# A change to a kernel

A Trainium2 kernel in raw Bass. Each change is traced through the code before it is run; then its result is given, and at the end why.

## The inputs

From the reference program:

~~~python
kernel_name = 'mk_dlrm_tower_d1_rec_r8_42eb0e'
~~~

The reference program's inputs, by name, type and shape:

~~~text
dense_ctx: float32 [512, 16]
ids: int32 [512, 39]
tbl_0: float32 [125000, 16]
tbl_1: float32 [12500, 16]
tbl_2: float32 [1250, 16]
tbl_3: float32 [1000, 16]
tbl_4: float32 [1250, 16]
tbl_5: float32 [1000, 16]
tbl_6: float32 [125000, 16]
tbl_7: float32 [1250, 16]
tbl_8: float32 [1250, 16]
tbl_9: float32 [125000, 16]
tbl_10: float32 [125000, 16]
tbl_11: float32 [12500, 16]
tbl_12: float32 [1250, 16]
tbl_13: float32 [125000, 16]
tbl_14: float32 [1000, 16]
tbl_15: float32 [125000, 16]
tbl_16: float32 [1250, 16]
tbl_17: float32 [1000, 16]
tbl_18: float32 [1250, 16]
tbl_19: float32 [1250, 16]
tbl_20: float32 [1000, 16]
tbl_21: float32 [1250, 16]
tbl_22: float32 [1000, 16]
tbl_23: float32 [125000, 16]
tbl_24: float32 [125000, 16]
tbl_25: float32 [1250, 16]
tbl_26: float32 [1250, 16]
tbl_27: float32 [125000, 16]
tbl_28: float32 [1000, 16]
tbl_29: float32 [125000, 16]
tbl_30: float32 [1250, 16]
tbl_31: float32 [1000, 16]
tbl_32: float32 [1250, 16]
tbl_33: float32 [1000, 16]
tbl_34: float32 [1250, 16]
tbl_35: float32 [125000, 16]
tbl_36: float32 [125000, 16]
tbl_37: float32 [1250, 16]
tbl_38: float32 [1250, 16]
W_top1: float32 [272, 512]
b_top1: float32 [512]
W_top2: float32 [512, 256]
b_top2: float32 [256]
W_top3: float32 [256, 1]
L0_rec_W0: float32 [1, 1521, 128]
L0_rec_W1: float32 [1, 4992, 128]
~~~

## The kernel

This version passes the check below. Parts that the changes do not touch are left out, as marked.

~~~python
from contextlib import ExitStack
import concourse.bass as bass
from concourse import mybir
F32 = mybir.dt.float32
BF16 = mybir.dt.bfloat16
F16 = mybir.dt.float16
F32R = mybir.dt.float32r
I32 = mybir.dt.int32
U8 = mybir.dt.uint8
ACT = mybir.ActivationFunctionType
ALU = mybir.AluOpType
B, M, D = 512, 39, 16
H = 128
CH = 128
NCH = B // CH
BB = 32
NB = CH // BB
GB = 8
NG = BB // GB
COLS = BB * D
P3 = 3 * M
PAIRS = M * (M + 1) // 2
NT = -(-PAIRS // 128)
FULL = NT - 1
LEFT = PAIRS - 128 * FULL
ROWS = [128] * FULL + [96]
DVE_ROUNDS = (1, 3, 5)
ACT_TO = [n - sum(m < n for m in DVE_ROUNDS) for n in range(NT + 1)]
DVE_TO = [n - ACT_TO[n] for n in range(NT + 1)]
LAG = 2
LAG1 = 4
LATE = (1, 3)
END = 32
G_AT = (3, 6)
MO = M + 1
QB = GB // 2
QC = MO * QB
HALF = D * QB
XBUFS = 3
K = NCH * NB
TILES = NT * K
RING = 4
RING2 = 8
HOT = 5
LATER = 4
DENSE, F1, F2 = 16, 512, 256
M1, M2 = F1 // 128, F2 // 128
SP = 125
VOCAB = [125000, 12500, 1250, 1000, 1250, 1000, 125000, 1250, 1250, 125000, 125000, 12500, 1250, 125000, 1000, 125000,
         1250, 1000, 1250, 1250, 1000, 1250, 1000, 125000, 125000, 1250, 1250, 125000, 1000, 125000, 1250, 1000, 1250,
         1000, 1250, 125000, 125000, 1250, 1250]
ORDER = [f for v in (1250, 1000) for f in range(M) if VOCAB[f] == v] + [f for f in range(M) if VOCAB[f] > 1250]
SETS = [(0, 8, 10), (8, 8, 10), (16, 9, 8)]
PAIRS_OF = [rows // 2 for _, _, rows in SETS]
E = 3 * 16
NS = 25
LOOKED = (3, 1, 1, 0)
PIECES = ((0, 16), (16, NS), (NS, M))
ACT_FIELDS = 5
def build_tower(nc, ids, tables, pair_w_a, pair_w_b, touches, select, w1, w_top1, w_dense, b_top1, w_top2, b_top2, w_top3,
                dense_t, ident_b, ident_f, own_row, ident_h, row_ids, small_tables, y):
    with ExitStack() as ctx:
        def sb(name, shape, dt=F32):
            return ctx.enter_context(nc.sbuf_tensor(name, shape, dt))
        def bank(name):
            return ctx.enter_context(nc.psum_tensor(name, [128, 512], F32))
        def sem(name):
            return ctx.enter_context(nc.semaphore(name))
        ids_sb = sb("ids_sb", [128, NCH * M], I32)
        pair_w = sb("pair_w", [128, NT, H])
        pair_w_hi = sb("pair_w_hi", [128, NT, H], F32R)
        pair_w_lo = sb("pair_w_lo", [128, FULL, H], F32R)
# ... lines 73 to 77 left out
        later_hot = sb("later_hot", [SP, HOT, LATER, CH], BF16)
# ... lines 79 to 89 left out
        idf = sb("idf", [128, 128])
# ... lines 91 to 96 left out
        with ExitStack() as early:
            def sb_early(name, shape, dt=F32):
                return early.enter_context(nc.sbuf_tensor(name, shape, dt))
# ... lines 100 to 114 left out
        x1h = sb("x1h", [H, COLS])
        x1_t = sb("x1_t", [128, NG * H])
        z2 = sb("z2", [128, CH])
        h1 = sb("h1", [128, M1, CH])
        h2 = sb("h2", [128, M2, CH])
        y_sb = sb("y_sb", [1, B])
        w1_sb = sb("w1_sb", [128, M, H])
        pair_bank = [bank("pair_bank0"), bank("pair_bank1")]
        turn_bank = bank("turn_bank")
        x1_bank = bank("x1_bank")
        x1_turn_bank = bank("x1_turn_bank")
        g_bank = [bank("g_bank0"), bank("g_bank1")]
        misc_bank = bank("misc_bank")
        h1_banks = ([turn_bank] * M1, [pair_bank[0], pair_bank[1], x1_bank, misc_bank])
        h2_banks = ([turn_bank] * M2, [turn_bank, g_bank[0]])
        y_bank = (turn_bank, g_bank[1])
        dense_bank = [x1_bank, x1_turn_bank, g_bank[0], g_bank[1]]
        id_bank = [turn_bank, x1_bank, g_bank[1], misc_bank]
        later_id_bank = [g_bank[0], x1_turn_bank]
        look_bank = [(pair_bank[0], pair_bank[1]), (g_bank[0], turn_bank), (x1_bank, g_bank[1])]
        ids_in = sem("ids_in")
        pair_w_in = sem("pair_w_in")
        row_id_in = sem("row_id_in")
        eye_in = sem("eye_in")
        ids_halved = sem("ids_halved")
        half_ok = sem("half_ok")
# ... lines 141 to 148 left out
        looked_ok = sem("looked_ok")
        picked = sem("picked")
# ... lines 151 to 171 left out
        sq_done = sem("sq_done")
# ... lines 173 to 182 left out
        xblk_done = sem("xblk_done")
# ... lines 184 to 188 left out
        x1_kept = sem("x1_kept")
        x1_turned = sem("x1_turned")
        x1_done = sem("x1_done")
# ... lines 192 to 203 left out
        def wait(eng, s, value):
            if value > 0:
                eng.wait_ge(s, value)
        def upper(ap):
            return ap.bitcast(BF16).rearrange("p (n two) -> p n two", two=2)[:, :, 1]
        def by_d(ap):
            return ap.rearrange("p (i d) -> p d i", d=D)
        def low_bytes(ap):
            return ap.rearrange("p f r d -> p (f r d)").bitcast(U8).rearrange(
                "p (n d four) -> p n four d", d=D, four=4)[:, :, 0:2, :]
        def pieces(c):
            return c + len(PIECES) + sum(late <= c for late in LATE)
        def wait_whole(eng, c, f1):
            if LOOKED[c]:
                eng.wait_ge(words_done, lookups(c) if c or f1 == M else sum(f + w <= f1 for f, w, _ in SETS))
            if c in LATE:
                eng.wait_ge(gathered[c], 16 * (END - first_gathered(c)))
                if f1 == M:
                    eng.wait_ge(gathered_end[c], 16 * (M - END))
            elif f1 == M:
                eng.wait_ge(gathered[c], gathers(c))
        def piece(c, f1):
            return [end for _, end in PIECES].index(f1) + 1 if c == 0 else pieces(c) - (f1 < M)
        def rows_before(n):
            return sum(PAIRS_OF[:n])
        def halved(bank):
            return bank[0:SP, :].bitcast(F16)
        def bank_fields(n):
            w = SETS[n][1]
            m = -(-w // 2)
            return (look_bank[n][0], 0, m), (look_bank[n][1], m, w - m)
        def looked_rows(bank, fields, row):
            return bank[:, 0:fields * 2 * E].rearrange("b (f r e) -> b f r e", r=2, e=E)[:, :, row, :]
        def picks(c, part):
            return len(SETS) + 2 * (c - 1) + part + 1
        def first_gathered(c):
            return (0, 8, 16, NS)[LOOKED[c]]
        def lookups(c):
            return sum(LOOKED[:c + 1])
        def gathers(c):
            return 16 * (M - first_gathered(c))
        def block_rows(k):
            return x3[:, k // NB % 2, k % NB * NG * 2:(k % NB + 1) * NG * 2, :, :].rearrange("p g d b -> p (g d b)")
        def hi(n):
            return prod_hi[0:ROWS[n % NT], n % RING2, :]
        def lo(n):
            return prod_lo[:, n % RING2, :] if n % NT < FULL else prod_hi[32:64, n % RING2, :]
        def g_cols(k, pair, half):
            b0 = (k % NB) * BB + pair * 2 * GB
            return g_sb[:, k // NB % 2, :, b0:b0 + 2 * GB].rearrange("p i (g h b) -> p i g h b", g=2, b=QB)[:, :, :, half, :]
        def g_out(k, pair, half):
            if k == K - 1 and pair == 1:
                return x1_turn_bank[:, 0:2 * QC] if half else turn_bank[:, 512 - 2 * QC:512]
            return g_bank[half][:, 0:2 * QC]
        def g_bank_cols(k, pair, half):
            return g_out(k, pair, half).rearrange("p (g b i) -> p i g b", g=2, b=QB)
        def x1_halves(k):
            return (slice(0, COLS // 2), slice(COLS // 2, COLS)) if k == K - 1 else (slice(0, COLS),)
        block = ctx.enter_context(nc.Block())
# ... lines 263 to 309 left out
        def _(pe):
            def turn(c, half, to):
                pe.wait_ge(split_first_done, pieces(c))
                pe.wait_ge(split_mid, pieces(c))
                pe.wait_ge(split_done, pieces(c))
                out = to[0:P3, :].bitcast(BF16).rearrange("p (d b) -> p d b", b=CH)
                for d in range(D // 2):
                    mm = pe.transpose(out[:, d, :], parts[:, half * D // 2 + d, :, :].rearrange("b q i -> b (q i)"),
                                      idb[:, :])
                mm.then_inc(turned, 1)
            def select_pair(n):
                k, t = divmod(n, NT)
                if n % (NT * NB) == 0:
                    pe.wait_ge(x3_a, k // NB + 1)
                    pe.wait_ge(x3_b, k // NB + 1)
                wait(pe, sq_done, n - 1)
                pe.matmul(pair_bank[n % 2][0:ROWS[t], :], sel[:, t, 0:ROWS[t]], block_rows(k),
                          start=True, stop=True).then_inc(pair_sel, 1)
            def turn_x(k):
                wait(pe, xblk_done, k)
                pe.wait_ge(x3_b, k // NB + 1)
                for g in range(NG):
                    mm = pe.matmul(misc_bank[:, g * MO:g * MO + M], block_rows(k)[:, g * H:(g + 1) * H],
                                   sel[:, 0, 0:M], start=True, stop=True)
                mm.then_inc(xt_done, 1)
            def layer1(n):
                k, t = divmod(n, NT)
                pe.wait_ge(lo_done, n + 1)
                if t == 0:
                    wait(pe, x1_kept, k)
                p = slice(0, ROWS[t])
                mm = pe.matmul(x1_bank[:, :], pair_w_hi[p, t, :], hi(n), start=(t == 0), stop=(t == FULL))
                if t < FULL:
                    pe.matmul(x1_bank[:, :], pair_w_hi[p, t, :], lo(n), start=False, stop=False)
                    mm = pe.matmul(x1_bank[:, :], pair_w_lo[p, t, :], hi(n), start=False, stop=False)
                mm.then_inc(l1_done, 1)
            def turn_x1(k):
                pe.wait_ge(x1_kept, k + 1)
                wait(pe, x1_done, k)
                c, j = divmod(k, NB)
                if j < 2 and c + 1 < NCH and LOOKED[c + 1]:
                    pe.wait_ge(picked, picks(c + 1, j))
                for g in range(NG):
                    if k == K - 1 and g == NG // 2:
                        pe.wait_ge(x1_kept, K + 1)
                    mm = pe.transpose(x1_turn_bank[:, g * H:(g + 1) * H], x1h[:, g * 128:(g + 1) * 128], idf[:, :])
                mm.then_inc(x1_turned, 1)
            def contract_d(k, pair):
                if k == 0:
                    pe.wait_ge(dense_act, 2)
                if pair == 0:
                    pe.wait_ge(x1_done, k + 1)
                    pe.wait_ge(xblk_done, k + 1)
                if k == K - 1 and pair == 1:
                    pe.wait_ge(x1_done, K + 1)
                    pe.wait_ge(y_kept, NCH - 1)
                else:
                    wait(pe, g_act, 2 * k + pair)
                    wait(pe, g_dve, 2 * k + pair)
                for at in range(2):
                    g = 2 * pair + at
                    for half in range(2):
                        rows = slice(half * HALF, (half + 1) * HALF)
                        mm = pe.matmul(g_out(k, pair, half)[:, at * QC:(at + 1) * QC], x1_t[rows, g * H:(g + 1) * H],
                                       xblk[rows, k % XBUFS, g, :, :].rearrange("p b i -> p (b i)"), start=True, stop=True)
                mm.then_inc(g_mm, 1)
            def look_up_later(c, part, r0, r1):
                for r in range(r0, r1):
                    at = HOT * (2 * (c - 1) + part) + r
                    pe.wait_ge(later_hot_done, at + 1)
                    for f in range(LATER):
                        rows = tab_parts0[:, LATER * part + f, 2 * r:2 * r + 2, :, :]
                        mm = pe.matmul(x1_turn_bank[:, f * 2 * E:(f + 1) * 2 * E], later_hot[:, r, f, :],
                                       rows.rearrange("p r q d -> p (r q d)"), start=(r == 0 and f == 0),
                                       stop=(r == HOT - 1 and f == LATER - 1))
                    mm.then_inc(later_row, 1)
            def layer2(c, i0, i1):
                if i0 == 0:
                    pe.wait_ge(g_act, 2 * NB * (c + 1))
                    pe.wait_ge(g_dve, 2 * NB * (c + 1))
                    wait(pe, y_kept, c)
                for i in range(i0, i1):
                    mm = pe.matmul(turn_bank[:, 0:CH], w1_sb[:, i, :], g_sb[:, c % 2, i, :], start=(i == 0), stop=(i == M - 1))
                if i1 == M:
                    mm.then_inc(z2_mm, 1)
            def columns(banks, m):
                return banks[m][:, m * CH:(m + 1) * CH]
            def h1_part(c, m, part, last=False):
                cols = slice(m * 128, (m + 1) * 128)
                w, rows = ((wtd[:, cols], dense_sb[:, c * CH:(c + 1) * CH]), (wt1[:, 0, cols], g_sb[:, c % 2, M, :]),
                           (wt1[:, 1, cols], z2[:, :]))[part]
                return pe.matmul(columns(h1_banks[last], m), w, rows, start=(part == (not last)), stop=(part == 2))
            def dense_part(m):
                pe.matmul(dense_bank[m][:, 0:B - CH], wtd[:, m * 128:(m + 1) * 128], dense_sb[:, 0:B - CH], start=True,
                          stop=True).then_inc(dense_mm, 1)
            def mlp1(c):
                pe.wait_ge(z2_done, c + 1)
                for m in range(M1):
                    for part in (1, 2):
                        mm = h1_part(c, m, part)
                    mm.then_inc(h1_mm, 1)
            def last_mlp1():
                for m in range(M1):
                    h1_part(NCH - 1, m, 1, True)
                pe.wait_ge(z2_done, NCH)
                for m in range(M1):
                    h1_part(NCH - 1, m, 2, True).then_inc(h1_mm, 1)
            def mlp2(c, last=False):
                if not last:
                    pe.wait_ge(h1_done, M1 * (c + 1))
                for m in range(M2):
                    for q in range(M1):
                        if last and m == 0:
                            pe.wait_ge(h1_done, M1 * c + q + 1)
                        mm = pe.matmul(columns(h2_banks[last], m), wt2[:, q, m * 128:(m + 1) * 128], h1[:, q, :],
                                       start=(q == 0), stop=(q == M1 - 1))
                    mm.then_inc(h2_mm, 1)
            def mlp3(c, last=False):
                if not last:
                    pe.wait_ge(h2_done, M2 * (c + 1))
                for q in range(M2):
                    if last:
                        pe.wait_ge(h2_done, M2 * c + q + 1)
                    mm = pe.matmul(y_bank[last][0:1, 0:CH], wt3[:, q:q + 1], h2[:, q, :], start=(q == 0),
                                   stop=(q == M2 - 1))
                mm.then_inc(y_mm, 1)
            def step(n):
                c, j, t = n // (NT * NB), n // NT % NB, n % NT
                m = n - LAG1
                k, u = divmod(m, NT)
                late = c in LATE and j == 0
                if late and t == 0:
                    layer1(m)
                    layer1(m + 1)
                    pe.wait_ge(sq_done, n - 1)
                    turn(c, 0, pair_bank[n % 2])
                    pe.wait_ge(xblk_done, n // NT)
                    turn(c, 1, misc_bank)
                    layer1(m + 2)
                if n < TILES:
                    select_pair(n)
                if m >= 0 and (not late or t >= LAG1):
                    layer1(m)
                if late and t == 2:
                    layer1(m + 1)
                if t == 0 and n < TILES:
                    turn_x(n // NT)
                if u == 0 and k >= 1:
                    turn_x1(k - 1)
                if u in G_AT and k >= 1:
                    contract_d(k - 1, G_AT.index(u))
                if n >= TILES:
                    return
                if j in (1, 2) and t < 3 and c + 1 < NCH and LOOKED[c + 1]:
                    if t == 0:
                        wait(pe, x1_done, (n // NT - 1))
                    look_up_later(c + 1, j - 1, 2 * t, min(2 * t + 2, HOT))
                if j == 2 and c >= 1:
                    layer2(c - 1, 3 * t, 3 * t + 3)
                if j == 3 and c >= 1 and t < 6:
                    layer2(c - 1, 21 + 3 * t, 24 + 3 * t)
                if j == 3 and c + 1 < NCH and t == 2 and c + 1 not in LATE:
                    pe.wait_ge(xblk_done, n // NT + 1)
                    turn(c + 1, 0, misc_bank)
                if j == 3 and c + 1 < NCH and t == 4 and c + 1 not in LATE:
                    pe.wait_ge(x3_a, c + 2)
                    turn(c + 1, 1, misc_bank)
                if j == 0 and c >= 2 and t == 2:
                    mlp1(c - 2)
                if j == 0 and c >= 2 and t == 6:
                    mlp2(c - 2)
                if j == 1 and c >= 2 and t == 3:
                    mlp3(c - 2)
# ... lines 483 to 495 left out
            for n in range(len(SETS)):
# ... lines 497 to 503 left out
                for r in range(PAIRS_OF[n]):
                    pe.wait_ge(onehot_done, rows_before(n) + r + 1)
                    for bank, first, fields in bank_fields(n):
                        for f in range(fields):
                            rows = tab_parts[n][:, first + f, 2 * r:2 * r + 2, :, :]
                            mm = pe.matmul(bank[:, f * 2 * E:(f + 1) * 2 * E], onehot[n][:, r, first + f, :],
                                           rows.rearrange("p r q d -> p (r q d)"), start=(r == 0 and f == 0),
                                           stop=(r == PAIRS_OF[n] - 1 and f == fields - 1))
                mm.then_inc(looked_up, 1)
            pe.wait_ge(later_ids_ok, NCH - 2)
            pe.wait_ge(pair_w_in, 48)
            for w_pair in (wa, wb):
                for t in range(NT):
                    mm = pe.matmul(x1_turn_bank[0:M, 0:H], touch[0:ROWS[t], t, :], w_pair[0:ROWS[t], t, :],
                                   start=(w_pair is wa and t == 0), stop=(w_pair is wb and t == NT - 1))
            mm.then_inc(touched, 1)
            pe.wait_ge(small_in, 32)
            pe.wait_ge(picked, len(SETS))
            turn(0, 0, turn_bank)
            turn(0, 1, misc_bank)
# ... lines 524 to 545 left out
            step(TILES + 2)
            step(TILES + 3)
            mlp2(NCH - 2)
            turn_x1(K - 1)
            mlp3(NCH - 2)
            pe.wait_ge(xblk_done, K)
            for m in range(M1):
                h1_part(NCH - 1, m, 0, True)
            for pair in range(2):
                contract_d(K - 1, pair)
            layer2(NCH - 1, 0, M)
            last_mlp1()
            mlp2(NCH - 1, True)
            mlp3(NCH - 1, True)
        @block.vector
        def _(dve):
            def split_rest(c, f0=0, f1=M):
                fields = slice(f0 * D, f1 * D)
                wait_whole(dve, c, f1)
                wait(dve, split_mid, pieces(c - 1) if c else 0)
                x = emb[:, c * M * D + f0 * D:c * M * D + f1 * D]
                dve.tensor_tensor(rest[:, fields], x, upper(x), ALU.subtract).then_inc(split_left, 1)
            def split_lo(c, f0=0, f1=M):
                fields = slice(f0 * D, f1 * D)
                dve.wait_ge(split_left, piece(c, f1))
                wait(dve, turned, 2 * c)
                dve.tensor_tensor(parts[:, :, 2, f0:f1], by_d(rest[:, fields]), by_d(upper(rest[:, fields])),
                                  ALU.subtract).then_inc(split_done, 1)
            def halve_ids():
                dve.wait_ge(ids_in, 16)
                small = ids_sb[:, :].rearrange("b (c f) -> b c f", c=NCH)[:, :, 0:NS]
                dve.tensor_scalar(half_i[:, :, :], small, 1, None, ALU.logical_shift_right).then_inc(ids_halved, 1)
                dve.wait_ge(ids_halved, 1)
                dve.tensor_copy(half_h[:, :, :], half_i[:, :, :]).then_inc(half_ok, 1)
                dve.tensor_scalar(odd[:, :, :], small, 1, None, ALU.bitwise_and).then_inc(odd_ok, 1)
# ... lines 581 to 590 left out
            def keep_low_rest():
                dve.wait_ge(tab_in[2], 32)
                dve.tensor_copy(tab_parts[2][:, ACT_FIELDS:, :, 1:3, :].rearrange("p f r q d -> p (f r) q d"),
                                low_bytes(tab[2][:, ACT_FIELDS:, :, :])).then_inc(tab_low_rest, 1)
            def pick(n):
                dve.wait_ge(odd_ok, 1)
                dve.wait_ge(looked_ok, n + 1)
                for bank, first, fields in bank_fields(n):
                    f0 = SETS[n][0] + first
                    last = dve.copy_predicated(looked[:, f0:f0 + fields, :, :].rearrange("b f q d -> b f (q d)"),
                                               odd[:, 0, f0:f0 + fields].unsqueeze(2).to_broadcast([128, fields, E]),
                                               looked_rows(bank, fields, 1))
                last.then_inc(picked, 1)
            def pick_later(c, part):
                dve.wait_ge(looked_ok, picks(c, part))
                f0 = LATER * part
                dve.copy_predicated(later_looked[:, f0:f0 + LATER, :, :].rearrange("b f q d -> b f (q d)"),
                                    odd[:, c, f0:f0 + LATER].unsqueeze(2).to_broadcast([128, LATER, E]),
                                    looked_rows(x1_turn_bank, LATER, 1)).then_inc(picked, 1)
            def words(n, c=0):
                f0, w, _ = SETS[n]
                done = lookups(c - 1) + n + 1 if c else n + 1
                dve.wait_ge(picked, picks(c, 1) if c else n + 1)
                low, words_in = (later_low[:, :], later_looked) if c else (low_word[:, f0 * D:(f0 + w) * D],
                                                                           looked[:, f0:f0 + w, :, :])
                dve.scalar_tensor_tensor(low.rearrange("b (f d) -> b f d", d=D), words_in[:, :, 2, :], 256.0,
                                         words_in[:, :, 1, :], ALU.mult, ALU.add).then_inc(low_ok, 1)
                dve.wait_ge(low_ok, done)
                at = (c * M + f0) * D
                dve.tensor_tensor(emb[:, at:at + w * D].bitcast(I32).rearrange("b (f d) -> b f d", d=D),
                                  words_in[:, :, 0, :].bitcast(I32), low.rearrange("b (f d) -> b f d", d=D),
                                  ALU.bitwise_or).then_inc(words_done, 1)
            def keep_turned(c, to):
                dve.wait_ge(turned, 2 * c + 1)
                dve.tensor_copy(x3[:, c % 2, :, 0:D // 2, :].rearrange("p g d b -> p d g b"),
                                to[0:P3, :].bitcast(BF16).rearrange("p (d g b) -> p d g b", g=NB * NG * 2,
                                                                    b=QB)).then_inc(x3_a, 1)
            def later_one_hot(c, part, r):
                at = HOT * (2 * (c - 1) + part) + r
                dve.wait_ge(later_ids_ok, c)
                wait(dve, later_row, at + 1 - HOT)
                dve.tensor_scalar(later_hot[:, r, :, :].rearrange("p w b -> p (w b)"),
                                  later_ids[:, c - 1, LATER * part:LATER * (part + 1), :].rearrange("p w b -> p (w b)"),
                                  row_id[:, 0, r:r + 1], None, ALU.is_equal).then_inc(later_hot_done, 1)
            def round_hi(n):
                k, t = divmod(n, NT)
                dve.wait_ge(sq_done, n + 1)
                wait(dve, l1_done, n + 1 - RING2)
                dve.tensor_copy(hi(n), prod[0:ROWS[t], n % RING, :]).then_inc(hi_dve, 1)
            def take_lo(n):
                k, t = divmod(n, NT)
                if t in DVE_ROUNDS:
                    dve.wait_ge(hi_dve, len(DVE_ROUNDS) * k + DVE_TO[t + 1])
                else:
                    dve.wait_ge(hi_act, (NT - len(DVE_ROUNDS)) * k + ACT_TO[t + 1])
                wait(dve, l1_done, n + 1 - RING2)
                rows = slice(0, 128) if t < FULL else slice(32, 64)
                dve.tensor_tensor(lo(n), prod[rows, n % RING, :], prod_hi[rows, n % RING2, :],
                                  ALU.subtract).then_inc(lo_done, 1)
            def tile(n):
                if n < TILES + 1 and (n - 1) % NT in DVE_ROUNDS:
                    round_hi(n - 1)
                if LAG <= n < TILES + LAG and not (n % (NT * NB) == 0 and n // (NT * NB) in LATE):
                    take_lo(n - LAG)
            def spread_x(k):
                dve.wait_ge(xt_done, k + 1)
                wait(dve, g_mm, 2 * (k - XBUFS + 1))
                x_turned = misc_bank[:, 0:NG * MO].rearrange("p (g i) -> p g i", g=NG)[:, :, 0:M]
                dve.tensor_tensor(xblk[:, k % XBUFS, :, :, 0:M], x_turned.unsqueeze(2).to_broadcast([128, NG, QB, M]),
                                  own[:, :].unsqueeze(1).unsqueeze(3).to_broadcast([128, NG, QB, M]),
                                  ALU.mult).then_inc(xblk_done, 1)
            def keep_g(k, pair):
                dve.wait_ge(g_mm, 2 * k + pair + 1)
                dve.tensor_copy(g_cols(k, pair, 1), g_bank_cols(k, pair, 1)).then_inc(g_dve, 1)
            def relu1(c, last=False):
                if not last:
                    dve.wait_ge(dense_act, 2)
                    dve.wait_ge(h1_mm, M1 * (c + 1))
                    for m in range(M1):
                        dve.scalar_tensor_tensor(h1[:, m, :], h1_banks[0][m][:, m * CH:(m + 1) * CH], bt1[:, m:m + 1],
                                                 dense_h1[:, m, c * CH:(c + 1) * CH], ALU.add, ALU.add).then_inc(h1_sum, 1)
                    dve.wait_ge(h1_sum, M1 * (c + 1))
                    for m in range(M1):
                        dve.tensor_scalar(h1[:, m, :], h1[:, m, :], 0.0, None, ALU.max).then_inc(h1_done, 1)
                    return
                for m in range(M1):
                    dve.wait_ge(h1_mm, M1 * c + (m + 1 if last else M1))
                    dve.tensor_scalar(h1[:, m, :], h1_banks[last][m][:, m * CH:(m + 1) * CH], bt1[:, m:m + 1], 0.0,
                                      ALU.add, ALU.max).then_inc(h1_done, 1)
            def step(n):
                c, j, t = n // (NT * NB), n // NT % NB, n % NT
                k = n // NT
                late = j == 3 and c + 1 in LATE
                splits = j == 3 and c + 1 < NCH and not late
                looks = c + 1 < NCH and LOOKED[c + 1]
                if c in LATE and j == 0 and t == 0:
                    keep_turned(c, pair_bank[n % 2])
                if t == 1 and splits:
                    spread_x(k)
                    split_lo(c + 1)
                tile(n)
                if t == 2 and not splits:
                    spread_x(k)
                if t == 4 and splits:
                    keep_turned(c + 1, misc_bank)
                if t == 1 and k >= 2:
                    keep_g(k - 2, 0)
                if t == 4 and k >= 2:
                    keep_g(k - 2, 1)
                if looks and j < 2 and t >= 2:
                    later_one_hot(c + 1, j, t - 2)
                if looks and j in (1, 2) and t == 3:
                    pick_later(c + 1, j - 1)
                if looks and j == 2 and t == 4:
                    words(0, c + 1)
                if j == 0 and c >= 2 and t == 5:
                    relu1(c - 2)
                if late and t == 4:
                    split_rest(c + 1, 0, END)
                if late and t == 5:
                    split_lo(c + 1, 0, END)
                if late and t == 6:
                    take_lo(n - 1)
                    split_rest(c + 1, END)
                    split_lo(c + 1, END)
                if j == 2 and t == 6 and c + 1 < NCH and c + 1 not in LATE:
                    split_rest(c + 1)
            halve_ids()
            dve.wait_ge(row_id_in, 16)
            for n in range(len(SETS)):
                one_hot(n)
            dve.wait_ge(own_in, 16)
# ... lines 723 to 725 left out
            dve.wait_ge(pair_w_in, 48)
            dve.tensor_tensor(pair_w[:, :, :], wa[:, :, :], wb[:, :, :], ALU.add).then_inc(pair_w_sum, 1)
            for n in range(2):
                pick(n)
# ... lines 730 to 734 left out
            split_rest(0, *PIECES[1])
            split_lo(0, *PIECES[1])
            split_rest(0, *PIECES[2])
            split_lo(0, *PIECES[2])
            dve.wait_ge(pair_w_sum, 1)
            dve.wait_ge(touched, 1)
            dve.tensor_tensor(pair_w[0:M, 0, :], pair_w[0:M, 0, :], x1_turn_bank[0:M, 0:H],
                              ALU.subtract).then_inc(pair_w_done, 1)
            keep_turned(0, turn_bank)
            dve.wait_ge(pair_w_split, 1)
            dve.scalar_tensor_tensor(pair_w_lo[:, :, :], pair_w[:, 0:FULL, :], 0.5, pair_w_hi[:, 0:FULL, :], ALU.mult,
                                     ALU.subtract)
            dve.scalar_tensor_tensor(pair_w_hi[64:96, FULL, :], pair_w[64:96, FULL, :], 0.5, pair_w_hi[64:96, FULL, :],
                                     ALU.mult, ALU.subtract).then_inc(pair_w_split, 1)
            for m in range(2):
                dve.wait_ge(dense_mm, m + 1)
                dve.tensor_copy(dense_h1[:, m, :], dense_bank[m][:, 0:B - CH]).then_inc(dense_dve, 1)
            for n in range(NB * NT):
                step(n)
# ... lines 754 to 765 left out
        def _(act):
            def keep_turned(c):
                act.wait_ge(turned, 2 * c + 2)
                act.activation(x3[:, c % 2, :, D // 2:D, :].rearrange("p g d b -> p d g b"),
                               misc_bank[0:P3, :].bitcast(BF16).rearrange("p (d g b) -> p d g b", g=NB * NG * 2, b=QB),
                               ACT.Copy).then_inc(x3_b, 1)
            def split_first(c, f0=0, f1=M):
                wait_whole(act, c, f1)
                wait(act, turned, 2 * c)
                act.activation(parts[:, :, 0, f0:f1],
                               by_d(upper(emb[:, c * M * D + f0 * D:c * M * D + f1 * D])), ACT.Copy).then_inc(split_first_done, 1)
            def split_second(c, f0=0, f1=M):
                act.wait_ge(split_left, piece(c, f1))
                wait(act, turned, 2 * c)
                act.activation(parts[:, :, 1, f0:f1],
                               by_d(upper(rest[:, f0 * D:f1 * D])), ACT.Copy).then_inc(split_mid, 1)
            def square(n):
                t = n % NT
                act.wait_ge(pair_sel, n + 1)
                wait(act, lo_done, n + 1 - RING)
                act.activation(prod[0:ROWS[t], n % RING, :], pair_bank[n % 2][0:ROWS[t], :], ACT.Square).then_inc(sq_done, 1)
            def round_hi(n):
                act.wait_ge(sq_done, n + 1)
                wait(act, l1_done, n + 1 - RING2)
                act.activation(hi(n), prod[0:ROWS[n % NT], n % RING, :], ACT.Copy).then_inc(hi_act, 1)
            def tile(n):
                if n < TILES:
                    square(n)
                if n >= 1 and (n - 1) % NT not in DVE_ROUNDS:
                    round_hi(n - 1)
            def keep_x1h(k):
                act.wait_ge(l1_done, NT * (k + 1))
                wait(act, x1_turned, k)
                for cols in x1_halves(k):
                    act.activation(x1h[:, cols], x1_bank[:, cols], ACT.Copy).then_inc(x1_kept, 1)
            def keep_x1(k):
                act.wait_ge(x1_turned, k + 1)
                wait(act, g_mm, 2 * k)
                for cols in x1_halves(k):
                    act.activation(x1_t[:, cols], x1_turn_bank[:, cols], ACT.Copy).then_inc(x1_done, 1)
            def keep_g(k, pair):
                act.wait_ge(g_mm, 2 * k + pair + 1)
                act.activation(g_cols(k, pair, 0), g_bank_cols(k, pair, 0), ACT.Copy).then_inc(g_act, 1)
            def keep_z2(c):
                act.wait_ge(z2_mm, c + 1)
                act.activation(z2[:, :], turn_bank[:, 0:CH], ACT.Copy).then_inc(z2_done, 1)
            def relu2(c, last=False):
                for m in range(M2):
                    act.wait_ge(h2_mm, M2 * c + (m + 1 if last else M2))
                    act.activation(h2[:, m, :], h2_banks[last][m][:, m * CH:(m + 1) * CH], ACT.Relu,
                                   bias=bt2[:, m:m + 1]).then_inc(h2_done, 1)
            def keep_y(c, last=False):
                act.wait_ge(y_mm, c + 1)
                act.activation(y_sb[:, c * CH:(c + 1) * CH], y_bank[last][0:1, 0:CH], ACT.Copy).then_inc(y_kept, 1)
            def step(n):
                c, j, t = n // (NT * NB), n // NT % NB, n % NT
                k = n // NT
                late = j == 3 and c + 1 in LATE
                splits = j == 3 and c + 1 < NCH and not late
                looks = c + 1 < NCH and LOOKED[c + 1]
                if t == 0 and j == 0 and c >= 2:
                    keep_z2(c - 2)
                if c in LATE and j == 0 and t == 0:
                    keep_turned(c)
                tile(n)
                if t == 0 and splits:
                    split_second(c + 1)
                if t == 3 and k >= 1:
                    keep_x1h(k - 1)
                if t == 1 and k >= 2:
                    keep_g(k - 2, 0)
                if t == 3 and looks and j in (1, 2):
                    keep_looked_later(c + 1, j - 1)
                if t == 4 and k >= 2:
                    keep_g(k - 2, 1)
                if t == 5 and k >= 1:
                    keep_x1(k - 1)
                if t == 5 and splits:
                    keep_turned(c + 1)
                if t == 1 and j == 1 and c >= 2:
                    relu2(c - 2)
                if t == 4 and j == 1 and c >= 2:
                    keep_y(c - 2)
                if late and t == 4:
                    split_first(c + 1, 0, END)
                if late and t == 5:
                    split_second(c + 1, 0, END)
                if late and t == 6:
                    split_first(c + 1, END)
                    split_second(c + 1, END)
                if j == 2 and t == 6 and c + 1 < NCH and c + 1 not in LATE:
                    split_first(c + 1)
            def keep_dense(m):
                act.wait_ge(dense_mm, m + 1)
                act.activation(dense_h1[:, m, :], dense_bank[m][:, 0:B - CH], ACT.Copy).then_inc(dense_act, 1)
            def keep_table(n):
                act.wait_ge(tab_in[n], 32)
                f, r = SETS[n][1:]
                act.activation(tab_parts[n][:, :, :, 0, :].rearrange("p f r d -> p (f r) d"),
                               upper(tab[n][:, :, :, :].rearrange("p f r d -> p (f r d)")).rearrange("p (n d) -> p n d", d=D),
                               ACT.Copy).then_inc(tab_hi, 1)
                mine = slice(0, f if n < 2 else ACT_FIELDS)
                act.activation(tab_parts[n][:, mine, :, 1:3, :].rearrange("p f r q d -> p (f r) q d"),
                               low_bytes(tab[n][:, mine, :, :]), ACT.Copy).then_inc(tab_low, 1)
            def keep_looked_up(n):
                act.wait_ge(looked_up, n + 1)
                for bank, first, fields in bank_fields(n):
                    f0 = SETS[n][0] + first
                    last = act.activation(looked[:, f0:f0 + fields, :, :].rearrange("b f q d -> b f (q d)"),
                                          looked_rows(bank, fields, 0), ACT.Copy)
                last.then_inc(looked_ok, 1)
            def keep_looked_later(c, part):
                act.wait_ge(later_row, HOT * (2 * (c - 1) + part + 1))
                f0 = LATER * part
                act.activation(later_looked[:, f0:f0 + LATER, :, :].rearrange("b f q d -> b f (q d)"),
                               looked_rows(x1_turn_bank, LATER, 0), ACT.Copy).then_inc(looked_ok, 1)
            def keep_later_ids():
                for c in range(1, NCH - 1):
                    act.wait_ge(later_spread, c)
                    act.activation(later_ids[:, c - 1, :, :].rearrange("p w b -> p (w b)"), halved(later_id_bank[c - 1]),
                                   ACT.Copy).then_inc(later_ids_ok, 1)
            keep_later_ids()
            keep_table(0)
# ... lines 889 to 922 left out
def kernel(**inputs):
# ... lines 924 to 929 left out
    def give(name, a):
        arrays[name] = np.ascontiguousarray(a)
        args.append(nc.dram_tensor(name, arrays[name].shape, mybir.dt.from_np(arrays[name].dtype),
                                   kind="ExternalInput").ap())
        return args.pop()
# ... lines 935 to 977 left out
    own_row = give("own_row", np.tile(np.eye(QB, dtype=np.float32), (128 // QB, 1)))
    y = nc.dram_tensor("y", (1, B), F32, kind="ExternalOutput").ap()
# ... lines 980 to 984 left out
~~~

## The check

Each version is built for the chip and then run in the instruction-level simulator with its race detector on. The run must end, and the outputs must be finite and agree with the reference within bounds. A version can fail by a data race, a semaphore race, a deadlock, NaN or inf, wrong values, a read of memory that it has not written, or a refusal by the build. The simulator fills memory that was never written with NaN and refuses most reads of bytes that still belong to an earlier tile.

## Change 1, to the kernel above

~~~diff
--- before.py
+++ after.py
@@ -29,8 +29,9 @@
 DVE_TO = [n - ACT_TO[n] for n in range(NT + 1)]
 LAG = 2
 LAG1 = 4
-LATE = (1, 3)
+LATE = (1, 2, 3)
 END = 32
+SEAM = 1
 G_AT = (3, 6)
 MO = M + 1
 QB = GB // 2
@@ -121,17 +122,16 @@
         w1_sb = sb("w1_sb", [128, M, H])
         pair_bank = [bank("pair_bank0"), bank("pair_bank1")]
         turn_bank = bank("turn_bank")
-        x1_bank = bank("x1_bank")
-        x1_turn_bank = bank("x1_turn_bank")
+        x1_banks = [bank("x1_bank0"), bank("x1_bank1")]
         g_bank = [bank("g_bank0"), bank("g_bank1")]
         misc_bank = bank("misc_bank")
-        h1_banks = ([turn_bank] * M1, [pair_bank[0], pair_bank[1], x1_bank, misc_bank])
+        h1_banks = ([turn_bank] * M1, [pair_bank[0], pair_bank[1], x1_banks[1], misc_bank])
         h2_banks = ([turn_bank] * M2, [turn_bank, g_bank[0]])
         y_bank = (turn_bank, g_bank[1])
-        dense_bank = [x1_bank, x1_turn_bank, g_bank[0], g_bank[1]]
-        id_bank = [turn_bank, x1_bank, g_bank[1], misc_bank]
-        later_id_bank = [g_bank[0], x1_turn_bank]
-        look_bank = [(pair_bank[0], pair_bank[1]), (g_bank[0], turn_bank), (x1_bank, g_bank[1])]
+        dense_bank = [x1_banks[0], x1_banks[1], g_bank[0], g_bank[1]]
+        id_bank = [turn_bank, x1_banks[0], g_bank[1], misc_bank]
+        later_id_bank = [g_bank[0], x1_banks[1]]
+        look_bank = [(pair_bank[0], pair_bank[1]), (g_bank[0], turn_bank), (x1_banks[0], g_bank[1])]
         ids_in = sem("ids_in")
         pair_w_in = sem("pair_w_in")
         row_id_in = sem("row_id_in")
@@ -238,6 +238,10 @@
             return len(SETS) + 2 * (c - 1) + part + 1
         def first_gathered(c):
             return (0, 8, 16, NS)[LOOKED[c]]
+        def later_bank(part):
+            return x1_banks[(part + 1) % 2]
+        def turned_x1(k):
+            return x1_banks[0 if k == K - 1 else k % 2]
         def lookups(c):
             return sum(LOOKED[:c + 1])
         def gathers(c):
@@ -253,7 +257,7 @@
             return g_sb[:, k // NB % 2, :, b0:b0 + 2 * GB].rearrange("p i (g h b) -> p i g h b", g=2, b=QB)[:, :, :, half, :]
         def g_out(k, pair, half):
             if k == K - 1 and pair == 1:
-                return x1_turn_bank[:, 0:2 * QC] if half else turn_bank[:, 512 - 2 * QC:512]
+                return turned_x1(k)[:, 0:2 * QC] if half else turn_bank[:, 512 - 2 * QC:512]
             return g_bank[half][:, 0:2 * QC]
         def g_bank_cols(k, pair, half):
             return g_out(k, pair, half).rearrange("p (g b i) -> p i g b", g=2, b=QB)
@@ -336,23 +340,22 @@
                 k, t = divmod(n, NT)
                 pe.wait_ge(lo_done, n + 1)
                 if t == 0:
-                    wait(pe, x1_kept, k)
+                    wait(pe, x1_done, k - 1)
+                    c, j = divmod(k, NB)
+                    if j in (1, 2) and c + 1 < NCH and LOOKED[c + 1]:
+                        pe.wait_ge(picked, picks(c + 1, j - 1))
                 p = slice(0, ROWS[t])
-                mm = pe.matmul(x1_bank[:, :], pair_w_hi[p, t, :], hi(n), start=(t == 0), stop=(t == FULL))
+                mm = pe.matmul(x1_banks[k % 2][:, :], pair_w_hi[p, t, :], hi(n), start=(t == 0), stop=(t == FULL))
                 if t < FULL:
-                    pe.matmul(x1_bank[:, :], pair_w_hi[p, t, :], lo(n), start=False, stop=False)
-                    mm = pe.matmul(x1_bank[:, :], pair_w_lo[p, t, :], hi(n), start=False, stop=False)
+                    pe.matmul(x1_banks[k % 2][:, :], pair_w_hi[p, t, :], lo(n), start=False, stop=False)
+                    mm = pe.matmul(x1_banks[k % 2][:, :], pair_w_lo[p, t, :], hi(n), start=False, stop=False)
                 mm.then_inc(l1_done, 1)
             def turn_x1(k):
                 pe.wait_ge(x1_kept, k + 1)
-                wait(pe, x1_done, k)
-                c, j = divmod(k, NB)
-                if j < 2 and c + 1 < NCH and LOOKED[c + 1]:
-                    pe.wait_ge(picked, picks(c + 1, j))
                 for g in range(NG):
                     if k == K - 1 and g == NG // 2:
                         pe.wait_ge(x1_kept, K + 1)
-                    mm = pe.transpose(x1_turn_bank[:, g * H:(g + 1) * H], x1h[:, g * 128:(g + 1) * 128], idf[:, :])
+                    mm = pe.transpose(turned_x1(k)[:, g * H:(g + 1) * H], x1h[:, g * 128:(g + 1) * 128], idf[:, :])
                 mm.then_inc(x1_turned, 1)
             def contract_d(k, pair):
                 if k == 0:
@@ -379,7 +382,7 @@
                     pe.wait_ge(later_hot_done, at + 1)
                     for f in range(LATER):
                         rows = tab_parts0[:, LATER * part + f, 2 * r:2 * r + 2, :, :]
-                        mm = pe.matmul(x1_turn_bank[:, f * 2 * E:(f + 1) * 2 * E], later_hot[:, r, f, :],
+                        mm = pe.matmul(later_bank(part)[:, f * 2 * E:(f + 1) * 2 * E], later_hot[:, r, f, :],
                                        rows.rearrange("p r q d -> p (r q d)"), start=(r == 0 and f == 0),
                                        stop=(r == HOT - 1 and f == LATER - 1))
                     mm.then_inc(later_row, 1)
@@ -433,10 +436,36 @@
                     mm = pe.matmul(y_bank[last][0:1, 0:CH], wt3[:, q:q + 1], h2[:, q, :], start=(q == 0),
                                    stop=(q == M2 - 1))
                 mm.then_inc(y_mm, 1)
+            def seam(c):
+                n, k = c * NB * NT, c * NB
+                for m in range(n - LAG1, n):
+                    layer1(m)
+                    if m % NT in G_AT:
+                        contract_d(k - 2, G_AT.index(m % NT))
+                turn_x1(k - 1)
+                contract_d(k - 1, 0)
+                pe.wait_ge(sq_done, n - 1)
+                turn(c, 0, pair_bank[n % 2])
+                pe.wait_ge(xblk_done, k)
+                turn(c, 1, misc_bank)
+                contract_d(k - 1, 1)
+                layer2(c - 1, 0, 3)
+                select_pair(n)
+                select_pair(n + 1)
+                turn_x(k)
+                layer2(c - 1, 3, 15)
+                select_pair(n + 2)
+                layer2(c - 1, 15, 27)
+                select_pair(n + 3)
+                layer2(c - 1, 27, M)
             def step(n):
                 c, j, t = n // (NT * NB), n // NT % NB, n % NT
                 m = n - LAG1
                 k, u = divmod(m, NT)
+                if c == SEAM and j == 0 and t < LAG1:
+                    if t == 0:
+                        seam(c)
+                    return
                 late = c in LATE and j == 0
                 if late and t == 0:
                     layer1(m)
@@ -454,19 +483,21 @@
                     layer1(m + 1)
                 if t == 0 and n < TILES:
                     turn_x(n // NT)
-                if u == 0 and k >= 1:
+                if u == 0 and k >= 1 and k != NB * SEAM:
                     turn_x1(k - 1)
-                if u in G_AT and k >= 1:
+                if u in G_AT and k >= 1 and k != NB * SEAM:
                     contract_d(k - 1, G_AT.index(u))
                 if n >= TILES:
                     return
-                if j in (1, 2) and t < 3 and c + 1 < NCH and LOOKED[c + 1]:
-                    if t == 0:
-                        wait(pe, x1_done, (n // NT - 1))
-                    look_up_later(c + 1, j - 1, 2 * t, min(2 * t + 2, HOT))
-                if j == 2 and c >= 1:
+                if c + 1 < NCH and LOOKED[c + 1]:
+                    if j in (0, 1) and t == NT - 1:
+                        wait(pe, x1_done, n // NT)
+                        look_up_later(c + 1, j, 0, 2)
+                    if j in (1, 2) and t < 2:
+                        look_up_later(c + 1, j - 1, 2 * t + 2, min(2 * t + 4, HOT))
+                if j == 2 and c >= 1 and c != SEAM:
                     layer2(c - 1, 3 * t, 3 * t + 3)
-                if j == 3 and c >= 1 and t < 6:
+                if j == 3 and c >= 1 and t < 6 and c != SEAM:
                     layer2(c - 1, 21 + 3 * t, 24 + 3 * t)
                 if j == 3 and c + 1 < NCH and t == 2 and c + 1 not in LATE:
                     pe.wait_ge(xblk_done, n // NT + 1)
@@ -514,7 +545,7 @@
             pe.wait_ge(pair_w_in, 48)
             for w_pair in (wa, wb):
                 for t in range(NT):
-                    mm = pe.matmul(x1_turn_bank[0:M, 0:H], touch[0:ROWS[t], t, :], w_pair[0:ROWS[t], t, :],
+                    mm = pe.matmul(x1_banks[1][0:M, 0:H], touch[0:ROWS[t], t, :], w_pair[0:ROWS[t], t, :],
                                    start=(w_pair is wa and t == 0), stop=(w_pair is wb and t == NT - 1))
             mm.then_inc(touched, 1)
             pe.wait_ge(small_in, 32)
@@ -549,6 +580,7 @@
             turn_x1(K - 1)
             mlp3(NCH - 2)
             pe.wait_ge(xblk_done, K)
+            pe.wait_ge(x1_done, K - 1)
             for m in range(M1):
                 h1_part(NCH - 1, m, 0, True)
             for pair in range(2):
@@ -606,7 +638,7 @@
                 f0 = LATER * part
                 dve.copy_predicated(later_looked[:, f0:f0 + LATER, :, :].rearrange("b f q d -> b f (q d)"),
                                     odd[:, c, f0:f0 + LATER].unsqueeze(2).to_broadcast([128, LATER, E]),
-                                    looked_rows(x1_turn_bank, LATER, 1)).then_inc(picked, 1)
+                                    looked_rows(later_bank(part), LATER, 1)).then_inc(picked, 1)
             def words(n, c=0):
                 f0, w, _ = SETS[n]
                 done = lookups(c - 1) + n + 1 if c else n + 1
@@ -650,7 +682,7 @@
             def tile(n):
                 if n < TILES + 1 and (n - 1) % NT in DVE_ROUNDS:
                     round_hi(n - 1)
-                if LAG <= n < TILES + LAG and not (n % (NT * NB) == 0 and n // (NT * NB) in LATE):
+                if LAG <= n < TILES + LAG and not (n % (NT * NB) == 0 and n // (NT * NB) in LATE or n == NT * NB * SEAM + 1):
                     take_lo(n - LAG)
             def spread_x(k):
                 dve.wait_ge(xt_done, k + 1)
@@ -683,8 +715,11 @@
                 late = j == 3 and c + 1 in LATE
                 splits = j == 3 and c + 1 < NCH and not late
                 looks = c + 1 < NCH and LOOKED[c + 1]
+                seam = c == SEAM and j == 0
                 if c in LATE and j == 0 and t == 0:
                     keep_turned(c, pair_bank[n % 2])
+                    if seam:
+                        keep_g(k - 1, 1)
                 if t == 1 and splits:
                     spread_x(k)
                     split_lo(c + 1)
@@ -693,13 +728,13 @@
                     spread_x(k)
                 if t == 4 and splits:
                     keep_turned(c + 1, misc_bank)
-                if t == 1 and k >= 2:
+                if t == 1 and k >= 2 and k - NB * SEAM not in (0, 1):
                     keep_g(k - 2, 0)
-                if t == 4 and k >= 2:
+                if t == 4 and k >= 2 and k - NB * SEAM not in (0, 1):
                     keep_g(k - 2, 1)
                 if looks and j < 2 and t >= 2:
                     later_one_hot(c + 1, j, t - 2)
-                if looks and j in (1, 2) and t == 3:
+                if looks and j in (1, 2) and t == 2:
                     pick_later(c + 1, j - 1)
                 if looks and j == 2 and t == 4:
                     words(0, c + 1)
@@ -711,8 +746,14 @@
                     split_lo(c + 1, 0, END)
                 if late and t == 6:
                     take_lo(n - 1)
+                    if c + 1 == SEAM:
+                        take_lo(n)
+                        keep_g(k - 1, 0)
+                        keep_g(k - 1, 1)
                     split_rest(c + 1, END)
                     split_lo(c + 1, END)
+                    if c + 1 == SEAM:
+                        keep_g(k, 0)
                 if j == 2 and t == 6 and c + 1 < NCH and c + 1 not in LATE:
                     split_rest(c + 1)
             halve_ids()
@@ -738,7 +779,7 @@
             split_lo(0, *PIECES[2])
             dve.wait_ge(pair_w_sum, 1)
             dve.wait_ge(touched, 1)
-            dve.tensor_tensor(pair_w[0:M, 0, :], pair_w[0:M, 0, :], x1_turn_bank[0:M, 0:H],
+            dve.tensor_tensor(pair_w[0:M, 0, :], pair_w[0:M, 0, :], x1_banks[1][0:M, 0:H],
                               ALU.subtract).then_inc(pair_w_done, 1)
             keep_turned(0, turn_bank)
             dve.wait_ge(pair_w_split, 1)
@@ -791,18 +832,18 @@
             def tile(n):
                 if n < TILES:
                     square(n)
-                if n >= 1 and (n - 1) % NT not in DVE_ROUNDS:
+                if n >= 1 and (n - 1) % NT not in DVE_ROUNDS and n != NT * NB * SEAM:
                     round_hi(n - 1)
             def keep_x1h(k):
                 act.wait_ge(l1_done, NT * (k + 1))
                 wait(act, x1_turned, k)
                 for cols in x1_halves(k):
-                    act.activation(x1h[:, cols], x1_bank[:, cols], ACT.Copy).then_inc(x1_kept, 1)
+                    act.activation(x1h[:, cols], x1_banks[k % 2][:, cols], ACT.Copy).then_inc(x1_kept, 1)
             def keep_x1(k):
                 act.wait_ge(x1_turned, k + 1)
                 wait(act, g_mm, 2 * k)
                 for cols in x1_halves(k):
-                    act.activation(x1_t[:, cols], x1_turn_bank[:, cols], ACT.Copy).then_inc(x1_done, 1)
+                    act.activation(x1_t[:, cols], turned_x1(k)[:, cols], ACT.Copy).then_inc(x1_done, 1)
             def keep_g(k, pair):
                 act.wait_ge(g_mm, 2 * k + pair + 1)
                 act.activation(g_cols(k, pair, 0), g_bank_cols(k, pair, 0), ACT.Copy).then_inc(g_act, 1)
@@ -827,18 +868,20 @@
                     keep_z2(c - 2)
                 if c in LATE and j == 0 and t == 0:
                     keep_turned(c)
+                    if c == SEAM:
+                        keep_g(k - 1, 1)
                 tile(n)
                 if t == 0 and splits:
                     split_second(c + 1)
-                if t == 3 and k >= 1:
+                if t == 3 and k >= 1 and k != NB * SEAM:
                     keep_x1h(k - 1)
-                if t == 1 and k >= 2:
+                if t == 1 and k >= 2 and k - NB * SEAM not in (0, 1):
                     keep_g(k - 2, 0)
-                if t == 3 and looks and j in (1, 2):
+                if t == 2 and looks and j in (1, 2):
                     keep_looked_later(c + 1, j - 1)
-                if t == 4 and k >= 2:
+                if t == 4 and k >= 2 and k - NB * SEAM not in (0, 1):
                     keep_g(k - 2, 1)
-                if t == 5 and k >= 1:
+                if t == 5 and k >= 1 and k != NB * SEAM:
                     keep_x1(k - 1)
                 if t == 5 and splits:
                     keep_turned(c + 1)
@@ -851,8 +894,16 @@
                 if late and t == 5:
                     split_second(c + 1, 0, END)
                 if late and t == 6:
+                    if c + 1 == SEAM:
+                        round_hi(n)
+                        keep_g(k - 1, 0)
+                        keep_x1h(k)
+                        keep_g(k - 1, 1)
+                        keep_x1(k)
                     split_first(c + 1, END)
                     split_second(c + 1, END)
+                    if c + 1 == SEAM:
+                        keep_g(k, 0)
                 if j == 2 and t == 6 and c + 1 < NCH and c + 1 not in LATE:
                     split_first(c + 1)
             def keep_dense(m):
@@ -878,7 +929,7 @@
                 act.wait_ge(later_row, HOT * (2 * (c - 1) + part + 1))
                 f0 = LATER * part
                 act.activation(later_looked[:, f0:f0 + LATER, :, :].rearrange("b f q d -> b f (q d)"),
-                               looked_rows(x1_turn_bank, LATER, 0), ACT.Copy).then_inc(looked_ok, 1)
+                               looked_rows(later_bank(part), LATER, 0), ACT.Copy).then_inc(looked_ok, 1)
             def keep_later_ids():
                 for c in range(1, NCH - 1):
                     act.wait_ge(later_spread, c)
~~~

### Trace

1. Hunks in diff order:
   - `LATE` gains 2, and `SEAM = 1` is new.
   - `x1_bank`/`x1_turn_bank` become `x1_banks[0]`/`[1]`; four bank lists, the touch matmul and its DVE read are renamed, and `h1_banks` has `x1_banks[1]` for m=2 where it had `x1_bank`.
   - `later_bank(part)` is bank 1 for part 0 and bank 0 for part 1. `turned_x1(k)` is bank k%2, with bank 0 for k=15.
   - `layer1` writes bank k%2 and waits `x1_done` k-1, plus `picked`. `turn_x1` loses its `x1_done` and `picked` waits.
   - PE gains `seam(c)`, skips around k=4, earlier lookups and a tail wait on `x1_done`.
   - DVE and ACT move `take_lo`, `round_hi`, `keep_g`, `keep_x1h` and `keep_x1` around n=27/28. `pick_later` and `keep_looked_later` move to t=2.

2. Constants: PAIRS=780, NT=7, FULL=6, K=16, TILES=112. The seam is n=28, k=4.

3. Do the two x1 banks hand over safely? Layer 1 of k=2 writes bank 0 after `x1_done >= 1`, so `keep_x1(0)`, the last reader of bank 0 for k=0, has finished. k=5 waits for 4, so `keep_x1(3)` is done. `turn_x1(k)` overwrites the bank that `keep_x1h(k)` read, after `x1_kept >= k+1`. The removed `x1_done` wait is therefore replaced by the one in `layer1`. For k=15 the transpose goes to bank 0, last read by `keep_x1(14)`. `contract_d(14, 0)`, at step 112 (m=108, u=3), waits `x1_done >= 15` earlier on PE, which orders it.

4. Can lookups meet layer 1 in a bank?
   - Chunk 0, part 0: rows 0,1 at n=6, rows 2,3 at n=7, row 4 at n=8, in bank 1. Layer 1 of k=0 is in bank 0. Layer 1 of k=1 begins at step 11 and waits `picked >= picks(1,0)=4`.
   - Part 1 starts at n=13 in bank 0 after `x1_done >= 1`, so `keep_x1(0)` is over. Layer 1 of k=2, at step 18, waits `picked >= 5`.
   - Chunk 1, part 0, n=34, bank 1: `x1_done >= 4`, so `keep_x1(3)` is done. Part 1, n=41: `x1_done >= 5`.
   No other start=True write falls in the bank while a lookup accumulates, so its written-bits survive.

5. Is bank 1 free of the dense copy at n=6? The lookup waits `later_hot_done >= 1`, raised by a DVE op that follows the `dense_bank[1]` copy. The Trainium skill (PSUM page) states that VectorE's queue is strict FIFO, which puts the copy ahead of it.

6. Do lookup producers come in time? One-hots r=0..4 are made at DVE t=2..6; PE uses them at t=6, then t=0 and t=1 of the next block. ACT at t=2 waits `later_row >= 5`, reached by PE at t=1. DVE at t=2 waits `looked_ok >= 4`, the first after three sets. For part 1 the one-hot of r=0 waits `later_row >= 1`, already met. No cycle appears.

7. Seam, PE order: layer1(24), contract_d(2,0), layer1(25), (26), (27), contract_d(2,1), turn_x1(3), contract_d(3,0), turn(1,0), turn(1,1), contract_d(3,1), layer2 and selects. Step 27 ended with layer1(23), and step 32 resumes at layer1(28). Tiles 28..31 are selected once each and step 32 selects 32. `turn_x1(2)` ran at step 25.

8. Do ACT and DVE meet that order without a cycle?
   - ACT at n=27: square(27), `round_hi(27)`, `keep_g(2,0)`, `keep_x1h(3)`, `keep_g(2,1)`, `keep_x1(3)`, splits, `keep_g(3,0)`.
   - DVE at n=27: `round_hi(26)`, `take_lo(25)`, (26), (27), `keep_g(2,0)`, `keep_g(2,1)`, splits, `keep_g(3,0)`.
   - `take_lo(27)` needs `hi_act >= 12+4=16`, given by ACT's `round_hi(27)`.
   - contract_d(2,0) needs `x1_done` 3 (ACT step 26) and g counts 4 (step 25). contract_d(2,1) needs counts 5, from `keep_g(2,0)`, whose `g_mm >= 5` is already raised.
   - `keep_x1h(3)` needs `l1_done >= 28`, issued before contract_d(2,1). turn_x1(3) then gets `x1_kept` 4.
   - `keep_x1(3)` needs `x1_turned` 4 and `g_mm` 6; contract_d(3,0) gets `x1_done` 4 and counts 6.
   The chain runs forward.

9. Turning chunk 1: `pieces(1)=1+3+1=5`, and the splits raise 3+2=5. `sq_done >= 27` frees `pair_bank[0]` (tile 26). `xblk_done >= 4` frees the misc bank, with spread_x(3) at DVE n=23. contract_d(3,1) needs counts 7 from `keep_g(3,0)` after the splits, whose `g_mm` 7 came from contract_d(3,0). At n=28 both engines keep the turned data, then `keep_g(3,1)`, giving 8. layer2 waits for 8 before select_pair(28), while ACT does `keep_g(3,1)` before square(28), so neither blocks the other.

10. Later selects: 30 needs `sq_done` 29 and 31 needs 30, from ACT steps 28 and 29. square(29) needs `lo_done >= 26`, already met. `take_lo(28)` at DVE n=30 needs `hi_act >= 17`, which is ACT's round at step 29.

11. Are moved operations done exactly once? `take_lo(26)` is skipped at n=28 and `take_lo(27)` at n=29; ACT's round of 27 is skipped at n=28. `keep_g` of k=2 and k=3 is skipped at k=4 and k=5 and resumes with k=4 at k=6. `keep_x1h(3)` and `keep_x1(3)` are skipped at k=4. layer2(0) covers 0-3, 3-15, 15-27 and 27-39; the old calls are excluded at c=1. Every count agrees.

12. layer2(0) now fills `turn_bank` early. Between the seam and `keep_z2(0)` at n=56 the printed code puts nothing else there; mlp1(0) waits `z2_done`.

13. Chunk 2 as late: `pieces(2)=7`, with splits 3+2+2. `wait_whole` wants `words_done >= 5`, raised after `picked >= 7`, and `gathered[2] >= 16*24`. The gather issue and `gathered_end` lie in left-out lines, so their form for chunk 2 is not visible.

14. Tail: last h1 m=2 goes to bank 1, whose final reader is `keep_x1h(15)`. PE's `x1_kept >= 17` inside `turn_x1(15)` covers both halves. The second half of that read is in bank 1 while the transposes write bank 0, so no bank conflict follows. contract_d(15,1) reuses bank 0 after `x1_done >= 17`.

15. Weighing: no fault is established. The riskiest new access is the lookup in a bank shared with layer 1; `wait(pe, x1_done, n // NT)` before it and the `picked` wait in `layer1` after it close that. What remains is the unseen gather code for chunk 2. The forecast is that the version passes.

Verdict before the run: it passes the check (chance of passing: 86 in 100).

### Result

The version passed the check. It also gave the right result on a Trainium2 chip.

## Why change 1 passed

A near version failed with a data race:

~~~text
PsumBankConflict: PSUM bank conflict (core 0): PE WRITE(x1_bank1) and the earlier Activation READ(x1_bank1) both use PSUM bank 4, partitions 0-31, and nothing orders them: the earlier instruction is Activation instruction #289 and engine PE is only synchronized with Activation instructions through #288.
Prior Instruction I-3783 : ACT Activation out=[dt.float32@x1h_set+256:[[512, 128], [1, 256]]] in=[dt.float32@x1_bank1_set+256:[[512, 128], [1, 256]], 0, 1, 0] func=ActivationFunctionType.Copy  update:S[x1_kept]++1
[cut]
~~~

From that version to this one:

~~~diff
--- before.py
+++ after.py
@@ -126,5 +126,5 @@
         g_bank = [bank("g_bank0"), bank("g_bank1")]
         misc_bank = bank("misc_bank")
-        h1_banks = ([turn_bank] * M1, [pair_bank[0], pair_bank[1], x1_banks[0], misc_bank])
+        h1_banks = ([turn_bank] * M1, [pair_bank[0], pair_bank[1], x1_banks[1], misc_bank])
         h2_banks = ([turn_bank] * M2, [turn_bank, g_bank[0]])
         y_bank = (turn_bank, g_bank[1])
@@ -241,4 +241,6 @@
         def later_bank(part):
             return x1_banks[(part + 1) % 2]
+        def turned_x1(k):
+            return x1_banks[0 if k == K - 1 else k % 2]
         def lookups(c):
             return sum(LOOKED[:c + 1])
@@ -256,5 +258,5 @@
         def g_out(k, pair, half):
             if k == K - 1 and pair == 1:
-                return x1_banks[1][:, 0:2 * QC] if half else turn_bank[:, 512 - 2 * QC:512]
+                return turned_x1(k)[:, 0:2 * QC] if half else turn_bank[:, 512 - 2 * QC:512]
             return g_bank[half][:, 0:2 * QC]
         def g_bank_cols(k, pair, half):
@@ -354,5 +356,5 @@
                     if k == K - 1 and g == NG // 2:
                         pe.wait_ge(x1_kept, K + 1)
-                    mm = pe.transpose(x1_banks[k % 2][:, g * H:(g + 1) * H], x1h[:, g * 128:(g + 1) * 128], idf[:, :])
+                    mm = pe.transpose(turned_x1(k)[:, g * H:(g + 1) * H], x1h[:, g * 128:(g + 1) * 128], idf[:, :])
                 mm.then_inc(x1_turned, 1)
             def contract_d(k, pair):
@@ -842,5 +844,5 @@
                 wait(act, g_mm, 2 * k)
                 for cols in x1_halves(k):
-                    act.activation(x1_t[:, cols], x1_banks[k % 2][:, cols], ACT.Copy).then_inc(x1_done, 1)
+                    act.activation(x1_t[:, cols], turned_x1(k)[:, cols], ACT.Copy).then_inc(x1_done, 1)
             def keep_g(k, pair):
                 act.wait_ge(g_mm, 2 * k + pair + 1)
~~~

The place where the near version failed is the last block, k = K - 1 = 15. `keep_x1h(15)` copies `x1_banks[1]` in two halves, taking `x1_kept` to 16 and then 17. `turn_x1(15)` starts at 16 and asks for `K + 1` = 17 only at `g == NG // 2`, so its first transposes may run during the second half's read.

`turned_x1` returns bank 0 for k = 15, so that overlap falls in two banks. Bank 0's last reader, `keep_x1(14)`, is behind `x1_done` 15, waited in `contract_d(14, 0)`.

The near version wrote `x1_banks[k % 2]`, bank 1. Its message shows the Activation read of `x1_bank1_set+256`, the second half, with PE synchronized only through #288, likely the first half. The PE instruction is not named; likely it is an early transpose. Different columns do not help: the PSUM page counts bank and quadrant.

The other edits follow: `keep_x1` reads the same bank, h1 with m = 2 moves to bank 1, and `g_out` to bank 0, so their `start=True` writes stay apart. In the kernel before the change, separate `x1_bank` and `x1_turn_bank` gave this protection.

The trace in hindsight. The forecast was right. Step 14 decided it: "The second half of that read is in bank 1 while the transposes write bank 0", with step 3 supplying the earlier reader of bank 0. Recounted and sound: 16 and 17 for `x1_kept`, `hi_act` 16 and 17, g counts 4 to 8, pieces 5 and 7, picks 4, 5 and 7. Step 15 ranked the lookup bank riskiest; the near run failed at the place of step 14. Step 13 left the gather issue for chunk 2 open, on left-out lines; the pass settles that it works in the simulator, and the chip's right result is reported separately.

To carry over. When a change merges a matmul's bank with the bank its transposes write, check any block whose copy-out is split in halves: a wait for the first half does not free the bank, since the PSUM page counts conflicts by bank and quadrant, not by columns.
